# A change to a kernel

A Trainium2 kernel in Tile. Each change is traced through the code before it is run; then its result is given, and at the end why.

## The inputs

The reference program's inputs, by name, type and shape:

~~~text
L0_attn_x: float32 [4, 2048, 256]
L0_attn_w_qkv: float32 [768, 256]
L0_attn_w_out: float32 [256, 256]
L0_ffn_w_router: float32 [8, 256]
L0_ffn_w_gate: float32 [512, 256]
L0_ffn_w_down: float32 [8, 256, 512]
L0_c: float32 [4, 256]
L0_wmod: float32 [256, 1536]
~~~

## The kernel

This version passes the check below.

~~~python
import math
from contextlib import ExitStack
import concourse.bass as bass
import concourse.tile as tile
from concourse import mybir
from concourse.masks import make_block_diagonal, make_identity, make_upper_triangular
from concourse._compat import with_exitstack
F32 = mybir.dt.float32
AF = mybir.ActivationFunctionType
ALU = mybir.AluOpType
AX = mybir.AxisListType
P = 128
NB, L, D = 4, 2048, 256
DH = 16
NE = 8
HID = 512
N = NB * L
CAP = math.ceil(N / NE * 1.25)
G = 512
NT = G // P
GPB = L // G
NH = D // P
HPH = P // DH
NF = HID // P
LN_EPS = 1e-5
DEN_EPS = 1e-6
GATE_EPS = 1e-6
I32 = mybir.dt.int32
SLOTS = NE * CAP
O_GB, O_CW, O_TOK, W = D, 2 * D, 2 * D + NE, 2 * D + NE + 4
FAR = 65536.0
TPE = CAP // P
BLOCKS = [(i, min(4, TPE - i)) for i in range(0, TPE, 4)]
@with_exitstack
def adaln_block(ctx: ExitStack, tc, x, wqkvT, woutT, wrT, wgT, wdT, cT, wmod, out):
    nc = tc.nc
    PSUM = bass.MemoryType.PSUM
    const = ctx.enter_context(tc.tile_pool(name="const", bufs=1))
    ps = ctx.enter_context(tc.tile_pool(name="ps", bufs=2, space=PSUM))
    tokens = ctx.enter_context(ExitStack())
    xpool = tokens.enter_context(tc.tile_pool(name="xpool", bufs=4))
    def bank(name):
        return ps.tile([P, 512], F32, tag="bank", name=name)
    xg = x.rearrange("(g j p) d -> g p j d", p=P, j=NT)
    og = out.rearrange("(g j p) d -> g p j d", p=P, j=NT)
    xs = {}
    def load_x(g):
        xs[g] = xpool.tile([P, NT, D], F32, tag="x", name=f"x_{g}")
        nc.sync.dma_start(xs[g], xg[g])
    ident = const.tile([P, P], F32, name="ident")
    make_identity(nc, ident)
    tri = const.tile([P, P], F32, name="tri")
    make_upper_triangular(nc, tri, 1.0, diag=True)
    bd = const.tile([P, P], F32, name="bd")
    make_block_diagonal(nc, bd, DH)
    ones = const.tile([P, P], F32, name="ones")
    nc.gpsimd.memset(ones, 1.0)
    ones_g = const.tile([P, G], F32, name="ones_g")
    nc.gpsimd.memset(ones_g, 1.0)
    hsel = const.tile([P, HPH], F32, name="hsel")
    nc.gpsimd.memset(hsel, 1.0)
    nc.gpsimd.affine_select(
        out=hsel, in_=hsel, compare_op=ALU.is_ge, fill=0.0, base=0,
        pattern=[[-DH, HPH]], channel_multiplier=1,
    )
    nc.gpsimd.affine_select(
        out=hsel, in_=hsel, compare_op=ALU.is_ge, fill=0.0, base=DH - 1,
        pattern=[[DH, HPH]], channel_multiplier=-1,
    )
    par = const.tile([P, 2], F32, name="par")
    for q in range(2):
        nc.vector.tensor_reduce(par[:, q : q + 1], hsel[:, q::2], AX.X, ALU.add)
    tri8 = const.tile([P, NE, NE], F32, name="tri8")
    nc.gpsimd.memset(tri8, 1.0)
    nc.gpsimd.affine_select(
        out=tri8, in_=tri8, compare_op=ALU.is_gt, fill=0.0, base=0,
        pattern=[[1, NE], [-1, NE]], channel_multiplier=0,
    )
    hpick = const.tile([P, NH, 32], F32, name="hpick")
    nc.gpsimd.memset(hpick, 0.0)
    for h in range(NH):
        nc.gpsimd.tensor_copy(hpick[:, h, h * HPH : (h + 1) * HPH], hsel)
    spread = const.tile([P, NT, NH * HPH, DH], F32, name="spread")
    nc.gpsimd.memset(spread, 1.0)
    for j in range(NT):
        for s in (1, -1):
            nc.gpsimd.affine_select(
                out=spread[:, j], in_=spread[:, j], compare_op=ALU.is_ge, fill=0.0, base=-32 * j * s,
                pattern=[[-s, NH * HPH], [0, DH]], channel_multiplier=s,
            )
    mhalf = const.tile([P, NT], F32, name="mhalf")
    nc.gpsimd.memset(mhalf, -0.5)
    vpads = []
    for i in range(2):
        vp = const.tile([P, NT, D // 32, 3, DH], F32, name=f"vpad{i}")
        nc.vector.memset(vp, 0.0)
        vpads.append(vp)
    slots = tc.dram_tile([SLOTS, W], F32, name="slots")
    free = const.tile([P, W], F32, name="free")
    nc.gpsimd.memset(free, 0.0)
    nc.gpsimd.memset(free[:, O_TOK : O_TOK + 1], FAR)
    tok0 = const.tile([P, NT], F32, name="tok0")
    nc.gpsimd.iota(tok0, pattern=[[P, NT]], base=0, channel_multiplier=1, allow_small_or_imprecise_dtypes=True)
    eoff = const.tile([P, NE], F32, name="eoff")
    nc.gpsimd.iota(eoff, pattern=[[CAP, NE]], base=-1, channel_multiplier=0, allow_small_or_imprecise_dtypes=True)
    wqkv_sb = const.tile([P, NH, 3 * D], F32, name="wqkv_sb")
    wout_sb = const.tile([P, NH, D], F32, name="wout_sb")
    wr_sb = const.tile([P, NH, NE], F32, name="wr_sb")
    wg_sb = const.tile([P, NH, HID], F32, name="wg_sb")
    wr32 = const.tile([P, NH, 32], F32, name="wr32")
    nc.gpsimd.memset(wr32, 0.0)
    modc = const.tile([P, 4, NH, NB], F32, name="modc")
    gab = const.tile([P, NB, 2, D], F32, name="gab")
    scb = const.tile([P, NB, 2, D], F32, name="scb")
    with tc.tile_pool(name="setup", bufs=1) as sp:
        c_sb = sp.tile([P, NH, NB], F32, name="c_sb")
        wmod_sb = sp.tile([P, NH, 6 * D], F32, name="wmod_sb")
        nc.scalar.dma_start(c_sb, cT.rearrange("(k p) b -> p k b", p=P))
        nc.scalar.dma_start(wmod_sb, wmod.rearrange("(k p) m -> p k m", p=P))
        load_x(0)
        nc.scalar.dma_start(wqkv_sb, wqkvT.rearrange("(k p) m -> p k m", p=P))
        nc.scalar.dma_start(wout_sb, woutT.rearrange("(k p) m -> p k m", p=P))
        nc.scalar.dma_start(wr_sb, wrT.rearrange("(k p) m -> p k m", p=P))
        nc.scalar.dma_start(wg_sb, wgT.rearrange("(k p) m -> p k m", p=P))
        load_x(1)
        th = sp.tile([P, NH, NB], F32, name="th_c")
        nc.scalar.activation(th, c_sb, AF.Tanh, scale=0.5)
        sc = sp.tile([P, NH, NB], F32, name="sc")
        nc.vector.scalar_tensor_tensor(sc, th, 1.0, c_sb, ALU.add, ALU.mult)
        nc.vector.tensor_scalar(sc, sc, 0.5, None, ALU.mult)
        sc_rep = sp.tile([P, NH * NB, P], F32, name="sc_rep")
        nc.vector.tensor_copy(
            sc_rep, sc.rearrange("p k b -> p (k b)").unsqueeze(2).to_broadcast([P, NH * NB, P])
        )
        pc = bank("pc")
        for i, m in enumerate((0, 1, 3, 4)):
            for h in range(NH):
                o = (i * NH + h) * NB
                for k in range(NH):
                    nc.tensor.matmul(
                        pc[:, o : o + NB],
                        wmod_sb[:, k, m * D + h * P : m * D + (h + 1) * P],
                        sc[:, k, :],
                        start=(k == 0),
                        stop=(k == NH - 1),
                    )
        nc.vector.tensor_copy(modc.rearrange("p a h b -> p (a h b)"), pc[:, : 4 * NH * NB])
        nc.vector.tensor_scalar(modc[:, 1::2], modc[:, 1::2], 1.0, None, ALU.add)
        nc.gpsimd.tensor_copy(wr32[:, :, :NE], wr_sb)
        for b in range(NB):
            pg = bank(f"pg_{b}")
            for i, m in enumerate((2, 5)):
                for k in range(NH):
                    nc.tensor.matmul(
                        pg[:, i * D : (i + 1) * D],
                        sc_rep[:, k * NB + b, :],
                        wmod_sb[:, k, m * D : (m + 1) * D],
                        start=(k == 0),
                        stop=(k == NH - 1),
                    )
            sgn = sp.tile([P, 2 * D], F32, tag="sgn", name=f"sgn_{b}")
            nc.vector.tensor_scalar(sgn, pg, 0.0, 2.0, ALU.is_ge, ALU.mult)
            neg = sp.tile([P, 2 * D], F32, tag="neg", name=f"neg_{b}")
            nc.vector.tensor_scalar(neg, pg, -1.0, 0.25, ALU.mult, ALU.max)
            nc.vector.tensor_tensor(neg, neg, pg, ALU.max)
            nc.vector.scalar_tensor_tensor(
                gab[:, b].rearrange("p a d -> p (a d)"), sgn, -1.0, neg, ALU.add, ALU.mult
            )
            pg = bank(f"pg2_{b}")
            for i, m in enumerate((3, 4)):
                for k in range(NH):
                    nc.tensor.matmul(
                        pg[:, i * D : (i + 1) * D],
                        sc_rep[:, k * NB + b, :],
                        wmod_sb[:, k, m * D : (m + 1) * D],
                        start=(k == 0),
                        stop=(k == NH - 1),
                    )
            nc.vector.tensor_copy(scb[:, b, 0, :], pg[:, :D])
            nc.vector.tensor_scalar(scb[:, b, 1, :], pg[:, D:], 1.0, None, ALU.add)
    ps_sc = tokens.enter_context(tc.tile_pool(name="ps_sc", bufs=1, space=PSUM))
    ps_o = tokens.enter_context(tc.tile_pool(name="ps_o", bufs=1, space=PSUM))
    ps_st = tokens.enter_context(tc.tile_pool(name="ps_st", bufs=1, space=PSUM))
    w1 = tokens.enter_context(tc.tile_pool(name="w1", bufs=1))
    w2 = tokens.enter_context(tc.tile_pool(name="w2", bufs=2))
    w4 = tokens.enter_context(tc.tile_pool(name="w4", bufs=4))
    small = tokens.enter_context(tc.tile_pool(name="small", bufs=2))
    hrows = []
    for i in range(2):
        hr = w1.tile([P, NT, W], F32, name=f"hrow{i}")
        nc.gpsimd.memset(hr[:, :, O_TOK:], 0.0)
        hrows.append(hr)
    def after(later, earlier):
        for e in earlier:
            tc.add_manual_dep(
                later.ins, e.ins.name, mybir.DependencyInfo(mybir.DependencyClass.Sync, mybir.DependencyReason.DATA),
                reason="rows in DRAM",
            )
    def apart(inst, group, join=True):
        tc.declare_no_dep(inst.ins, group=group, query=mybir.DependencyQuery.ANY_SYNC, reason="different rows")
        if join:
            tc.add_to_no_dep_group(group, inst.ins)
    G_ = {}
    def stats(g, which, j, src):
        if j == 0:
            G_[f"st{which}"] = small.tile([P, NT, 6], F32, tag=f"st{which}", name=f"st{which}_{g}")
        nc.vector.bn_stats(G_[f"st{which}"][:, j, :], src[:, j, :])
    def spread_of(g, which):
        n = f"{which}_{g}"
        st = G_.pop(f"st{which}")
        mv = small.tile([P, NT, 2], F32, tag=f"mv{which}", name=f"mv{n}")
        for j in range(NT):
            nc.vector.bn_aggr(mv[:, j, :], st[:, j, :])
        ve = small.tile([P, NT], F32, tag=f"ve{which}", name=f"ve{n}")
        nc.vector.tensor_scalar(ve, mv[:, :, 1], LN_EPS, None, ALU.add)
        rstd = small.tile([P, NT], F32, tag=f"rstd{which}", name=f"rstd{n}")
        nc.gpsimd.tensor_tensor(rstd, ve, mhalf, ALU.pow)
        G_["mr", which] = mv, rstd
    def normalise(g, which, src):
        n = f"{which}_{g}"
        mv, rstd = G_.pop(("mr", which))
        nmr = small.tile([P, NT], F32, tag=f"nmr{which}", name=f"nmr{n}")
        nc.vector.scalar_tensor_tensor(nmr, mv[:, :, 0], -1.0, rstd, ALU.mult, ALU.mult)
        xn = w1.tile([P, NT, D], F32, tag=f"xn{which}", name=f"xn{n}")
        for j in range(NT):
            nc.scalar.activation(
                xn[:, j, :], src[:, j, :], AF.Identity, bias=nmr[:, j : j + 1], scale=rstd[:, j : j + 1]
            )
        G_[f"xn{which}", g] = xn
    def to_features(g, which, m):
        b = g // GPB
        xn = G_.pop((f"xn{which}", g))
        hT = w1.tile([P, NH, G], F32, tag=f"hT{which}", name=f"hT{which}_{g}")
        for h in range(NH):
            pt = bank(f"pt{which}_{g}_{h}")
            for j in range(NT):
                nc.tensor.transpose(pt[:, j * P : (j + 1) * P], xn[:, j, h * P : (h + 1) * P], ident)
            nc.scalar.activation(
                hT[:, h, :], pt, AF.Identity,
                bias=modc[:, m, h, b : b + 1], scale=modc[:, m + 1, h, b : b + 1],
            )
        G_[f"hT{which}", g] = hT
    def project(g, name, h, o, bufs):
        if h == 0:
            G_[name, g] = w2.tile([P, NH, G], F32, tag=name, name=f"{name}_{g}", bufs=bufs)
        hT, dst = G_["hTa", g], G_[name, g]
        pq = bank(f"p{name}_{g}_{h}")
        for k in range(NH):
            nc.tensor.matmul(
                pq, wqkv_sb[:, k, o + h * P : o + (h + 1) * P], hT[:, k, :], start=(k == 0), stop=(k == NH - 1)
            )
        ex = w2.tile([P, G], F32, tag="ex", name=f"ex{name}_{g}_{h}")
        nc.scalar.activation(ex, pq, AF.Exp)
        re = w2.tile([P, G], F32, tag="re", name=f"re{name}_{g}_{h}")
        nc.scalar.activation(re, pq, AF.Relu)
        nc.vector.scalar_tensor_tensor(dst[:, h, :], ex, 1.0, re, ALU.min, ALU.add)
    def values(g, j):
        hT, vp = G_["hTa", g], vpads[g % 2]
        pv = bank(f"pv_{g}_{j}")
        for i in range(2):
            for k in range(NH):
                nc.tensor.matmul(
                    pv[:, i * D : (i + 1) * D],
                    hT[:, k, (j + i) * P : (j + i + 1) * P],
                    wqkv_sb[:, k, 2 * D : 3 * D],
                    start=(k == 0),
                    stop=(k == NH - 1),
                )
        for i in range(2):
            nc.scalar.copy(
                vp[:, j + i, :, 0::2, :],
                pv[:, i * D : (i + 1) * D].rearrange("p (a q e) -> p a q e", q=2, e=DH),
            )
    def keys_by_token(g):
        kT = G_["k", g]
        kk = G_["kk", g] = w2.tile([P, NT, NH, P], F32, tag="kk", name=f"kk_{g}")
        for j in range(0, NT, 2):
            pk = bank(f"pk_{g}_{j}")
            for i in range(2):
                for h in range(NH):
                    nc.tensor.transpose(
                        pk[:, (i * NH + h) * P : (i * NH + h + 1) * P],
                        kT[:, h, (j + i) * P : (j + i + 1) * P],
                        ident,
                    )
            nc.scalar.copy(kk[:, j : j + 2].rearrange("p j h s -> p (j h s)"), pk)
    def running_keys(g):
        kT = G_["k", g]
        zc = w2.tile([P, NH, G], F32, tag="zc", name=f"zc_{g}")
        for h in range(NH):
            nc.vector.tensor_tensor_scan(
                zc[:, h, :], ones_g, kT[:, h, :],
                0.0 if g % GPB == 0 else G_["zc", g - 1][:, h, G - 1 : G],
                ALU.mult, ALU.add,
            )
        G_["zc", g] = zc
        G_.pop(("zc", g - 1), None)
    def times_keys(g, h):
        if h == 0:
            G_["zq", g] = w1.tile([P, NH, G], F32, tag="zq", name=f"zq_{g}")
        nc.gpsimd.tensor_tensor(G_["zq", g][:, h, :], G_["zc", g][:, h, :], G_["q", g][:, h, :], ALU.mult)
    def denominators(g):
        zq = G_.pop(("zq", g))
        pd = bank(f"pd_{g}")
        for h in range(NH):
            for j in range(NT):
                nc.tensor.matmul(
                    pd[32 * j : 32 * j + 32, :P], hpick[:, h, :], zq[:, h, j * P : (j + 1) * P],
                    start=(h == 0), stop=(h == NH - 1),
                )
        den = small.tile([P, P], F32, tag="den", name=f"den_{g}")
        nc.vector.tensor_scalar(den, pd[:, :P], DEN_EPS, None, ALU.max)
        rden = small.tile([P, P], F32, tag="rden", name=f"rden_{g}")
        nc.vector.reciprocal(rden, den)
        G_["rden", g] = rden
    def scaled_q(g):
        rden, qT = G_.pop(("rden", g)), G_.pop(("q", g))
        qs = w2.tile([P, NH, G], F32, tag="qs", name=f"qs_{g}")
        qeo = w2.tile([P, NH, 2, G], F32, tag="qeo", name=f"qeo_{g}")
        for h in range(NH):
            pr = bank(f"pr_{g}_{h}")
            for j in range(NT):
                nc.tensor.matmul(
                    pr[:, j * P : (j + 1) * P],
                    spread[:, j, h * HPH : (h + 1) * HPH, :].rearrange("p a e -> p (a e)"), rden,
                    start=True, stop=True,
                )
            nc.vector.tensor_tensor(qs[:, h, :], qT[:, h, :], pr, ALU.mult)
            for q in range(2):
                nc.scalar.activation(qeo[:, h, q, :], qs[:, h, :], AF.Copy, scale=par[:, q : q + 1])
        G_["qs", g], G_["qeo", g] = qs, qeo
    def scores(g, j):
        kT, qeo = G_["k", g], G_["qeo", g]
        cols = slice(j * P, (j + 1) * P)
        psc = ps_sc.tile([P, 4, NH, 2, P], F32, tag="psc", name=f"psc_{g}_{j}")
        for h in range(NH):
            for a in range(4):
                r = 32 * a
                nc.tensor.matmul(
                    psc[:, a, h], kT[r : r + 32, h, cols], qeo[r : r + 32, h, :, cols],
                    start=True, stop=True,
                )
        for m in range(2):
            at = w4.tile([P, 2 * NH * 2, P], F32, tag="at", name=f"at_{g}_{j}_{m}")
            masked = nc.vector.tensor_tensor(
                at,
                psc[:, 2 * m : 2 * m + 2].rearrange("p i h q t -> p (i h q) t"),
                tri.unsqueeze(1).to_broadcast([P, 2 * NH * 2, P]),
                ALU.mult,
            )
            G_["at", g, j, m] = at.rearrange("p (i h q) t -> p i h q t", i=2, h=NH)
        return masked
    def keep_state(g, j):
        if g % GPB == 0 and j == 0:
            G_["s_acc"] = w1.tile([P, NH, P], F32, tag="s_acc", name=f"s_acc_{g}")
        pst, vp, s_acc = ps_st.tile([P, 512], F32, tag="pst", name=f"pst_{g}_{j}"), vpads[g % 2], G_["s_acc"]
        for h in range(NH):
            nc.tensor.matmul(
                pst[:, h * P : (h + 1) * P], G_["kk", g][:, j, h, :], vp[:, j, h * 4 : h * 4 + 4, 0::2, :],
                start=True, stop=True,
            )
        flat = s_acc.rearrange("p h e -> p (h e)")
        if g % GPB == 0 and j == 0:
            nc.vector.tensor_copy(flat, pst[:, : NH * P])
        else:
            nc.vector.tensor_tensor(flat, flat, pst[:, : NH * P], ALU.add)
        s_msk = w2.tile([P, NH, P], F32, tag="s_msk", name=f"s_msk_{g}_{j}")
        nc.gpsimd.tensor_tensor(s_msk, s_acc, bd.unsqueeze(1).to_broadcast([P, NH, P]), ALU.mult)
        G_["s_new"] = s_msk
    def from_state(g, j):
        po = G_["po", g, j] = ps_o.tile([P, 512], F32, tag="po", name=f"po_{g}_{j}")
        if g % GPB == 0 and j == 0:
            return
        for h in range(NH):
            nc.tensor.matmul(
                po[:, h * P : (h + 1) * P], G_["s_old"][:, h, :], G_["qs", g][:, h, j * P : (j + 1) * P],
                start=(h == 0), stop=False,
            )
    def attend(g, j):
        po, vp = G_.pop(("po", g, j)), vpads[g % 2]
        att = [G_.pop(("at", g, j, m)) for m in range(2)]
        first = g % GPB == 0 and j == 0
        for h in range(NH):
            for q in range(2):
                for a in range(4):
                    nc.tensor.matmul(
                        po[32 * a : 32 * a + 32, h * P : (h + 1) * P],
                        vp[:, j, h * 4 + a, q : q + 2, :],
                        att[a // 2][:, a % 2, h, q, :],
                        start=(first and q == 0),
                        stop=(q == 1 and (first or h == NH - 1)),
                    )
        oT = w2.tile([P, NH, P], F32, tag="oT", name=f"oT_{g}_{j}")
        nc.scalar.copy(oT.rearrange("p h t -> p (h t)"), po[:, : NH * P])
        G_["oT", g, j] = oT
    def project_out(g, j):
        b = g // GPB
        if g % GPB == 0 and j == 0:
            wob = G_["wob"] = w1.tile([P, NH, D], F32, tag="wob", name=f"wob_{g}")
            for h in range(NH):
                nc.gpsimd.tensor_tensor(wob[:, h, :], wout_sb[:, h, :], gab[:, b, 0, :], ALU.mult)
        oT, xt = G_.pop(("oT", g, j)), xs[g]
        pw = bank(f"pw_{g}_{j}")
        for h in range(NH):
            nc.tensor.matmul(pw[:, :D], oT[:, h, :], G_["wob"][:, h, :], start=(h == 0), stop=(h == NH - 1))
        nc.vector.tensor_tensor(xt[:, j, :], xt[:, j, :], pw[:, :D], ALU.add)
        stats(g, "m", j, xt)
    to_slots, added = [], []
    def second_norm(g):
        b = g // GPB
        xt = xs[g]
        added.append(nc.sync.dma_start(og[g], xt))
        hr = hrows[g % 2]
        if g % GPB < 2:
            nc.gpsimd.tensor_copy(
                hr[:, :, O_GB : O_GB + D], gab[:, b, 1, :].unsqueeze(1).to_broadcast([P, NT, D])
            )
        nc.gpsimd.tensor_scalar(hr[:, :, O_TOK], tok0, float(g * G), None, ALU.add)
    def row_inputs(g, j):
        b = g // GPB
        h2 = hrows[g % 2][:, j, :D]
        nc.gpsimd.tensor_tensor(h2, G_["xm", g][:, j, :], scb[:, b, 1, :], ALU.mult)
        nc.gpsimd.tensor_tensor(h2, h2, scb[:, b, 0, :], ALU.add)
    def logits(g):
        hT = G_.pop(("hTm", g))
        pl = bank(f"pl_{g}")
        for k in range(NH):
            for j in range(NT):
                nc.tensor.matmul(
                    pl[32 * j : 32 * j + 32, :P], wr32[:, k, :], hT[:, k, j * P : (j + 1) * P],
                    start=(k == 0), stop=(k == NH - 1),
                )
        lgT = small.tile([P, P], F32, tag="lgT", name=f"lgT_{g}")
        nc.scalar.copy(lgT, pl[:, :P])
        G_["lgT", g] = lgT
    state = {}
    def ranks(g):
        lt = bank(f"lt_{g}")
        nc.tensor.transpose(lt[:, :P], G_.pop(("lgT", g)), ident)
        lg = lt[:, :P].rearrange("p (j e) -> p j e", j=NT)[:, :, :NE]
        def wide(t):
            return t.unsqueeze(2).to_broadcast([P, NT, NE])
        mx = small.tile([P, NT], F32, tag="mx", name=f"mx_{g}")
        nc.vector.tensor_reduce(mx, lg, AX.X, ALU.max)
        gt_ = small.tile([P, NT, NE], F32, tag="gates", name=f"gates_{g}")
        nc.vector.tensor_tensor(gt_, lg, wide(mx), ALU.subtract)
        nc.scalar.activation(gt_, gt_, AF.Exp)
        sm = small.tile([P, NT], F32, tag="sm", name=f"sm_{g}")
        nc.vector.tensor_reduce(sm, gt_, AX.X, ALU.add)
        nc.vector.reciprocal(sm, sm)
        nc.vector.tensor_tensor(gt_, gt_, wide(sm), ALU.mult)
        shape = [P, NT, NE, NE]
        other = gt_.unsqueeze(2).to_broadcast(shape)
        own = gt_.unsqueeze(3).to_broadcast(shape)
        ahead = small.tile(shape, F32, tag="ahead", name=f"ahead_{g}")
        nc.vector.tensor_tensor(ahead, other, own, ALU.is_gt)
        tie = small.tile(shape, F32, tag="tie", name=f"tie_{g}")
        nc.vector.tensor_tensor(tie, other, own, ALU.is_equal)
        nc.vector.tensor_tensor(tie, tie, tri8.unsqueeze(1).to_broadcast(shape), ALU.mult)
        nc.vector.tensor_tensor(ahead, ahead, tie, ALU.add)
        mask = small.tile([P, NT, NE], F32, tag="mask", name=f"mask_{g}")
        rank = small.tile([P, NT, NE], F32, tag="rank", name=f"rank_{g}")
        nc.vector.tensor_reduce(rank, ahead, AX.X, ALU.add)
        nc.vector.tensor_scalar(mask, rank, 1.5, None, ALU.is_lt)
        cnt = small.tile([P, NT + 1, NE], F32, tag="cnt", name=f"cnt_{g}")
        if g == 0:
            nc.gpsimd.memset(cnt[:, 0, :], 0.0)
        else:
            nc.gpsimd.tensor_copy(cnt[:, 0, :], state["cnt"][:, NT, :])
        for j in range(NT):
            nc.gpsimd.tensor_tensor(cnt[:, j + 1, :], cnt[:, j, :], mask[:, j, :], ALU.add)
        state["cnt"] = cnt
        G_["route", g] = gt_, mask, rank, cnt
    def dispatch(g):
        gt_, mask, rank, cnt = G_.pop(("route", g))
        hr = hrows[g % 2]
        def wide(t):
            return t.unsqueeze(2).to_broadcast([P, NT, NE])
        pp = bank(f"pp_{g}")
        nc.tensor.matmul(
            pp[:, : NT * NE], tri, mask.rearrange("p j e -> p (j e)"), start=True, stop=False
        )
        nc.tensor.matmul(
            pp[:, : NT * NE], ones, cnt[:, :NT, :].rearrange("p j e -> p (j e)"), start=False, stop=True
        )
        flat = gt_.rearrange("p j e -> p (j e)")
        slot = small.tile([P, NT, NE], F32, tag="slot", name=f"slot_{g}")
        sflat = slot.rearrange("p j e -> p (j e)")
        nc.vector.tensor_scalar(sflat, pp[:, : NT * NE], float(CAP) + 0.5, FAR, ALU.is_gt, ALU.mult)
        nc.vector.tensor_tensor(sflat, sflat, pp[:, : NT * NE], ALU.add)
        nc.vector.tensor_tensor(slot, slot, eoff.unsqueeze(1).to_broadcast([P, NT, NE]), ALU.add)
        keep = small.tile([P, NT, NE], F32, tag="keep", name=f"keep_{g}")
        kflat = keep.rearrange("p j e -> p (j e)")
        nc.vector.scalar_tensor_tensor(
            kflat, pp[:, : NT * NE], float(CAP) + 0.5, mask.rearrange("p j e -> p (j e)"), ALU.is_lt, ALU.mult
        )
        nc.vector.tensor_tensor(flat, flat, kflat, ALU.mult)
        s2 = small.tile([P, NT], F32, tag="s2", name=f"s2_{g}")
        nc.vector.tensor_reduce(s2, gt_, AX.X, ALU.add)
        nc.vector.tensor_scalar(s2, s2, GATE_EPS, None, ALU.add)
        nc.vector.reciprocal(s2, s2)
        nc.vector.scalar_tensor_tensor(
            hr[:, :, O_CW : O_CW + NE], gt_, 0.5, wide(s2), ALU.mult, ALU.mult
        )
        idx = small.tile([P, 2, NT], I32, tag="idx", name=f"idx_{g}")
        sel = small.tile([P, NT, NE], F32, tag="sel", name=f"sel_{g}")
        own_slot = small.tile([P, 2, NT], F32, tag="own_slot", name=f"own_slot_{g}")
        for c in range(2):
            nc.vector.scalar_tensor_tensor(sel, rank, float(c), slot, ALU.is_equal, ALU.mult)
            nc.vector.tensor_reduce(own_slot[:, c, :], sel, AX.X, ALU.add)
        nc.vector.tensor_copy(idx, own_slot)
        G_["idx", g] = idx
    def free_slots(i, then):
        for e in range(NE):
            at = e * CAP + i * P
            init = nc.sync.dma_start(slots[at : at + P, :], free)
            apart(init, "to_slots", join=False)
            after(init, [then])
    def send(g, j):
        idx, hr = G_["idx", g], hrows[g % 2]
        for c in range(2):
            row = nc.gpsimd.indirect_dma_start(
                out=slots[:, :],
                out_offset=bass.IndirectOffsetOnAxis(ap=idx[:, c, j : j + 1], axis=0),
                in_=hr[:, j, :],
                in_offset=None,
                bounds_check=SLOTS - 1,
                oob_is_err=False,
            )
            apart(row, "to_slots")
            to_slots.append(row)
    rows, wds = {}, {}
    def load_rows(e):
        wds[e] = e3.tile([P, NF, D], F32, tag="wd", name=f"wd_{e}", bufs=3)
        nc.scalar.dma_start(wds[e], wdT[:, e * D : (e + 1) * D].rearrange("(f p) d -> p f d", p=P))
        rows[e] = []
        for i, n in BLOCKS:
            r = e3.tile([P, 4, W], F32, tag="rows", name=f"rows_{e}_{i}")
            at = e * CAP + i * P
            load = nc.sync.dma_start(
                r[:, :n, :], slots[at : at + n * P, :].rearrange("(j p) w -> p j w", p=P)
            )
            after(load, to_slots)
            rows[e].append(r)
    def expert(e):
        xc = xcs[e % 2]
        toks = []
        for (i, n), r in zip(BLOCKS, rows[e]):
            tok = e6.tile([P, 4], I32, tag="tok", name=f"tok_{e}_{i}")
            nc.vector.tensor_copy(tok[:, :n], r[:, :n, O_TOK])
            toks.append(tok)
            for j in range(n):
                got = nc.gpsimd.indirect_dma_start(
                    out=xc[:, i + j, :],
                    out_offset=None,
                    in_=out[:, :],
                    in_offset=bass.IndirectOffsetOnAxis(ap=tok[:, j : j + 1], axis=0),
                    bounds_check=N - 1,
                    oob_is_err=False,
                )
                after(got, added)
        added.clear()
        for (i, n), r, tok in zip(BLOCKS, rows.pop(e), toks):
            m = n * P
            hT = e2.tile([P, NH, G], F32, tag="hT", name=f"hTe_{e}_{i}")
            for h in range(NH):
                pt = bank(f"pte_{e}_{i}_{h}")
                for j in range(n):
                    nc.tensor.transpose(pt[:, j * P : (j + 1) * P], r[:, j, h * P : (h + 1) * P], ident)
                nc.scalar.copy(hT[:, h, :m], pt[:, :m])
            hid = e2.tile([P, NF, G], F32, tag="hid", name=f"hid_{e}_{i}")
            for f in range(NF):
                ph = mbank(f"ph_{e}_{i}_{f}")
                for k in range(NH):
                    nc.tensor.matmul(
                        ph[:, :m],
                        wg_sb[:, k, f * P : (f + 1) * P],
                        hT[:, k, :m],
                        start=(k == 0),
                        stop=(k == NH - 1),
                    )
                th = e2.tile([P, G], F32, tag="th", name=f"th_{e}_{i}_{f}")
                nc.scalar.activation(th[:, :m], ph[:, :m], AF.Tanh, scale=0.5)
                nc.vector.scalar_tensor_tensor(hid[:, f, :m], th[:, :m], 1.0, ph[:, :m], ALU.add, ALU.mult)
            pe = ps_e.tile([P, 4, D], F32, tag="psc", name=f"pe_{e}_{i}")
            y = e2.tile([P, 4, D], F32, tag="y", name=f"y_{e}_{i}")
            for j in range(n):
                for f in range(NF):
                    nc.tensor.matmul(
                        pe[:, j, :],
                        hid[:, f, j * P : (j + 1) * P],
                        wds[e][:, f, :],
                        start=(f == 0),
                        stop=(f == NF - 1),
                    )
                nc.vector.scalar_tensor_tensor(
                    y[:, j, :], pe[:, j, :], r[:, j, O_CW + e : O_CW + e + 1], r[:, j, O_GB : O_GB + D],
                    ALU.mult, ALU.mult,
                )
                nc.vector.tensor_tensor(y[:, j, :], y[:, j, :], xc[:, i + j, :], ALU.add)
                put = nc.gpsimd.indirect_dma_start(
                    out=out[:, :],
                    out_offset=bass.IndirectOffsetOnAxis(ap=tok[:, j : j + 1], axis=0),
                    in_=y[:, j, :],
                    in_offset=None,
                    bounds_check=N - 1,
                    oob_is_err=False,
                )
                apart(put, f"expert_{e}")
                added.append(put)
    NG = N // G
    ET = mybir.EngineType
    with tc.manual_schedule(engines={ET.PE, ET.Activation, ET.DVE}):
        for g in range(2):
            for j in range(NT):
                stats(g, "a", j, xs[g])
            spread_of(g, "a")
            normalise(g, "a", xs[g])
            to_features(g, "a", 0)
            if g == 0:
                load_x(2)
                for h in range(NH):
                    project(0, "k", h, D, 2)
                running_keys(0)
                for h in range(NH):
                    project(0, "q", h, 0, 1)
                    times_keys(0, h)
                values(0, 0)
                values(0, 2)
                denominators(0)
                keys_by_token(0)
                scaled_q(0)
        last = None
        for s in range((NG + 2) * NT):
            g, j = divmod(s, NT)
            nxt = g + 1 if g + 1 < NG else None
            nrm = g + 2 if g + 2 < NG else None
            prv = g - 1 if 0 <= g - 1 < NG else None
            old = g - 2 if g >= 2 else None
            def done(last=last):
                if last is not None:
                    project_out(*last)
                    if last[1] == NT - 1:
                        second_norm(last[0])
            if g < NG:
                masked = scores(g, j)
                if 2 <= s < TPE + 2:
                    free_slots(s - 2, masked)
            if last is not None:
                attend(*last)
            if nxt is not None and j == 2:
                denominators(nxt)
            if prv is not None and j == 3:
                logits(prv)
            if g < NG and not (g % GPB == GPB - 1 and j == NT - 1):
                keep_state(g, j)
            if j == 0:
                if nxt is not None:
                    project(nxt, "k", 0, D, 2)
                done()
                if nxt is not None:
                    project(nxt, "k", 1, D, 2)
                    project(nxt, "q", 0, 0, 1)
                if prv is not None:
                    spread_of(prv, "m")
                if old is not None:
                    dispatch(old)
                if nxt is not None:
                    running_keys(nxt)
                    times_keys(nxt, 0)
            elif j == 1:
                if nxt is not None:
                    project(nxt, "q", 1, 0, 1)
                    times_keys(nxt, 1)
                if prv is not None:
                    normalise(prv, "m", xs[prv])
                    G_["xm", prv] = G_["xnm", prv]
                done()
                if nxt is not None:
                    values(nxt, 0)
                if nrm is not None:
                    for i in range(NT):
                        stats(nrm, "a", i, xs[nrm])
                    spread_of(nrm, "a")
                if g + 3 < NG:
                    load_x(g + 3)
            elif j == 2:
                if nxt is not None:
                    values(nxt, 2)
                done()
                if prv is not None:
                    to_features(prv, "m", 2)
                if nrm is not None:
                    normalise(nrm, "a", xs[nrm])
                if nxt is not None:
                    scaled_q(nxt)
            else:
                if nxt is not None:
                    keys_by_token(nxt)
                done()
                if nrm is not None:
                    to_features(nrm, "a", 0)
                if prv is not None:
                    ranks(prv)
                    xs.pop(prv)
            if old is not None:
                send(old, j)
            if prv is not None and j >= 1:
                for i in {1: (0,), 2: (1, 2), 3: (3,)}[j]:
                    row_inputs(prv, i)
            last = None
            if g < NG:
                from_state(g, j)
                G_["s_old"] = G_.get("s_new")
                last = (g, j)
    tokens.close()
    ps_m = ctx.enter_context(tc.tile_pool(name="ps_m", bufs=2, space=PSUM))
    ps_e = ctx.enter_context(tc.tile_pool(name="ps_e", bufs=2, space=PSUM))
    def mbank(name):
        return ps_m.tile([P, 512], F32, tag="mbank", name=name)
    e2 = ctx.enter_context(tc.tile_pool(name="e2", bufs=2))
    e3 = ctx.enter_context(tc.tile_pool(name="e3", bufs=5))
    e6 = ctx.enter_context(tc.tile_pool(name="e6", bufs=6))
    xcs = []
    for i in range(2):
        xc = e2.tile([P, TPE, D], F32, tag=f"xc{i}", name=f"xc{i}", bufs=1)
        nc.vector.memset(xc, 0.0)
        xcs.append(xc)
    load_rows(0)
    for e in range(NE):
        if e + 1 < NE:
            load_rows(e + 1)
        expert(e)
def kernel(L0_attn_x, L0_attn_w_qkv, L0_attn_w_out, L0_ffn_w_router, L0_ffn_w_gate, L0_ffn_w_down, L0_c, L0_wmod):
    import numpy as np
    import concourse.bacc as bacc
    from concourse.bass_utils import run_bass_kernel_spmd
    def arr(a):
        return np.ascontiguousarray(np.asarray(a))
    ins = {
        "x": arr(L0_attn_x).reshape(N, D),
        "wqkvT": arr(np.asarray(L0_attn_w_qkv).T),
        "woutT": arr(np.asarray(L0_attn_w_out).T),
        "wrT": arr(np.asarray(L0_ffn_w_router).T),
        "wgT": arr(np.asarray(L0_ffn_w_gate).T),
        "wdT": arr(np.asarray(L0_ffn_w_down).transpose(2, 0, 1)).reshape(HID, NE * D),
        "cT": arr(np.asarray(L0_c).T),
        "wmod": arr(L0_wmod),
    }
    nc = bacc.Bacc("TRN2", target_bir_lowering=False, num_devices=1)
    aps = [
        nc.dram_tensor(f"in_{name}_dram", a.shape, mybir.dt.from_np(a.dtype), kind="ExternalInput").ap()
        for name, a in ins.items()
    ]
    o = nc.dram_tensor("out_0_dram", (N, D), F32, kind="ExternalOutput").ap()
    with tile.TileContext(nc) as tc:
        adaln_block(tc, *aps, o)
    r = run_bass_kernel_spmd(nc, [{f"in_{n}_dram": a for n, a in ins.items()}], core_ids=[0])
    return r.results[0]["out_0_dram"].reshape(NB, L, D)
~~~

## The check

Each version is built for the chip and then run in the instruction-level simulator with its race detector on. The run must end, and the outputs must be finite and agree with the reference within bounds. A version can fail by a data race, a semaphore race, a deadlock, NaN or inf, wrong values, a read of memory that it has not written, or a refusal by the build. The simulator fills memory that was never written with NaN and refuses most reads of bytes that still belong to an earlier tile. Tile gives a tile its slot at its first write; tiles of one tag take their slots in the order in which the code first writes them, while other ready work may be reordered; a deadlock over slots is found when the kernel is built.

## Change 1, to the kernel above

~~~diff
--- before.py
+++ after.py
@@ -471,18 +471,23 @@
             nc.gpsimd.tensor_tensor(cnt[:, j + 1, :], cnt[:, j, :], mask[:, j, :], ALU.add)
         state["cnt"] = cnt
         G_["route", g] = gt_, mask, rank, cnt
-    def dispatch(g):
-        gt_, mask, rank, cnt = G_.pop(("route", g))
-        hr = hrows[g % 2]
-        def wide(t):
-            return t.unsqueeze(2).to_broadcast([P, NT, NE])
-        pp = bank(f"pp_{g}")
+    def positions(g):
+        gt_, mask, rank, cnt = G_["route", g]
+        pp = G_["pp"] = bank(f"pp_{g}")
         nc.tensor.matmul(
             pp[:, : NT * NE], tri, mask.rearrange("p j e -> p (j e)"), start=True, stop=False
         )
         nc.tensor.matmul(
             pp[:, : NT * NE], ones, cnt[:, :NT, :].rearrange("p j e -> p (j e)"), start=False, stop=True
         )
+        pos = small.tile([P, NT * NE], F32, tag="pos", name=f"pos_{g}")
+        nc.scalar.copy(pos, pp[:, : NT * NE])
+        G_["pos"] = pos
+    def dispatch(g):
+        gt_, mask, rank, cnt = G_.pop(("route", g))
+        hr, pp = hrows[g % 2], G_.pop("pos")
+        def wide(t):
+            return t.unsqueeze(2).to_broadcast([P, NT, NE])
         flat = gt_.rearrange("p j e -> p (j e)")
         slot = small.tile([P, NT, NE], F32, tag="slot", name=f"slot_{g}")
         sflat = slot.rearrange("p j e -> p (j e)")
@@ -610,17 +615,19 @@
                 added.append(put)
     NG = N // G
     ET = mybir.EngineType
-    with tc.manual_schedule(engines={ET.PE, ET.Activation, ET.DVE}):
-        for g in range(2):
+    with tc.manual_schedule(engines={ET.PE, ET.Activation, ET.DVE, ET.Pool}):
+        for g in range(3):
+            if g == 1:
+                load_x(2)
             for j in range(NT):
                 stats(g, "a", j, xs[g])
             spread_of(g, "a")
-            normalise(g, "a", xs[g])
-            to_features(g, "a", 0)
+            if g < 2:
+                normalise(g, "a", xs[g])
+                to_features(g, "a", 0)
+                for h in range(NH):
+                    project(g, "k", h, D, 2)
             if g == 0:
-                load_x(2)
-                for h in range(NH):
-                    project(0, "k", h, D, 2)
                 running_keys(0)
                 for h in range(NH):
                     project(0, "q", h, 0, 1)
@@ -655,58 +662,61 @@
             if g < NG and not (g % GPB == GPB - 1 and j == NT - 1):
                 keep_state(g, j)
             if j == 0:
+                if nrm is not None:
+                    normalise(nrm, "a", xs[nrm])
                 if nxt is not None:
-                    project(nxt, "k", 0, D, 2)
+                    project(nxt, "q", 0, 0, 1)
                 done()
                 if nxt is not None:
-                    project(nxt, "k", 1, D, 2)
-                    project(nxt, "q", 0, 0, 1)
+                    project(nxt, "q", 1, 0, 1)
+                    running_keys(nxt)
+                    for h in range(NH):
+                        times_keys(nxt, h)
                 if prv is not None:
                     spread_of(prv, "m")
                 if old is not None:
-                    dispatch(old)
-                if nxt is not None:
-                    running_keys(nxt)
-                    times_keys(nxt, 0)
+                    positions(old)
             elif j == 1:
                 if nxt is not None:
-                    project(nxt, "q", 1, 0, 1)
-                    times_keys(nxt, 1)
+                    keys_by_token(nxt)
+                done()
+                if nrm is not None:
+                    to_features(nrm, "a", 0)
+                if nxt is not None:
+                    values(nxt, 0)
                 if prv is not None:
                     normalise(prv, "m", xs[prv])
                     G_["xm", prv] = G_["xnm", prv]
-                done()
-                if nxt is not None:
-                    values(nxt, 0)
-                if nrm is not None:
-                    for i in range(NT):
-                        stats(nrm, "a", i, xs[nrm])
-                    spread_of(nrm, "a")
+                    xs.pop(prv)
                 if g + 3 < NG:
                     load_x(g + 3)
+                if old is not None:
+                    dispatch(old)
             elif j == 2:
                 if nxt is not None:
                     values(nxt, 2)
                 done()
                 if prv is not None:
                     to_features(prv, "m", 2)
-                if nrm is not None:
-                    normalise(nrm, "a", xs[nrm])
                 if nxt is not None:
                     scaled_q(nxt)
+                if g + 3 < NG:
+                    for i in range(NT):
+                        stats(g + 3, "a", i, xs[g + 3])
+                    spread_of(g + 3, "a")
             else:
-                if nxt is not None:
-                    keys_by_token(nxt)
+                if nrm is not None:
+                    project(nrm, "k", 0, D, 2)
                 done()
                 if nrm is not None:
-                    to_features(nrm, "a", 0)
+                    project(nrm, "k", 1, D, 2)
                 if prv is not None:
                     ranks(prv)
-                    xs.pop(prv)
-            if old is not None:
-                send(old, j)
+            if old is not None and j >= 1:
+                for i in {1: (0,), 2: (1, 2), 3: (3,)}[j]:
+                    send(old, i)
             if prv is not None and j >= 1:
-                for i in {1: (0,), 2: (1, 2), 3: (3,)}[j]:
+                for i in {1: (0,), 2: (1,), 3: (2, 3)}[j]:
                     row_inputs(prv, i)
             last = None
             if g < NG:
~~~

### Trace

1. The diff, hunk by hunk.
 - `dispatch` is split. `positions(g)` runs the two prefix matmuls into a `"bank"` tile and ACT copies 32 columns to a new `small` tile with tag `pos`. `dispatch` takes `G_.pop("pos")` under the name `pp`.
 - `manual_schedule` gains `ET.Pool`, so Pool also keeps written order.
 - The prologue runs `range(3)`. `load_x(2)` moves to g == 1, `stats`/`spread_of` cover g = 2, and k of groups 0 and 1 is projected there.
 - j == 0: `normalise(nrm)`, both q projections of `nxt`, `running_keys`, both `times_keys`, and `positions(old)`.
 - j == 1: `keys_by_token(nxt)`, `done()`, `to_features(nrm)`, `values(nxt, 0)`, `normalise(prv, "m")`, `xs.pop`, `load_x(g + 3)`, `dispatch(old)`.
 - j == 2: `values(nxt, 2)`, `done()`, `to_features(prv, "m", 2)`, `scaled_q(nxt)`, and stats of g + 3.
 - j == 3: k projections of `nrm` around `done()`, then `ranks(prv)`.
 - `send` and `row_inputs` trips are shifted.

2. `positions`/`dispatch`. `ranks(prv)` at j = 3 of trip g sets `G_["route", g-1]`. At j = 0 of trip g+1 that group is `old`; `positions` reads it and sets `G_["pos"]`, and j = 1 pops it. The operands inside `dispatch` are `[P, 32]` SBUF tiles of the same shape as `pp[:, : NT * NE]`, which VectorE may read. ACT reads PSUM and writes SBUF, which is legal. `pos` costs 128 bytes per buffer. The leftover `G_["pp"]` is never read. This hunk holds.

3. Keys without a group number: does `G_["mr", "a"]` get overwritten? The prologue does spread 0, normalise 0, spread 1, normalise 1, spread 2. Trip 0 pops group 2 at j = 0, then spreads group 3 at j = 2; trip 1 pops group 3. In the middle, trip 7 pops group 9 and spreads group 10. The last spread is group 15 in trip 12, popped in trip 13 (`nrm` = 15). One set per pop throughout.

4. The `x` slots (`bufs=4`). In trip 1, j = 1, `load_x(4)` needs the slot of x_0. Its readers are `project_out(0, 3)` and the store in `second_norm(0)` at j = 0, and `normalise(0, "m")`, written just before `load_x`. All precede it. `row_inputs` reads `G_["xm", prv]`, which is the `xnm` tile, so `xs.pop(prv)` loses nothing.

5. `k` has two buffers. k_{g+2} is first written at j = 3 of trip g. The readers of k_g are `scores(g, 3)` at the top of that step, plus `running_keys(g)` and `keys_by_token(g)` in earlier trips. No reader is left behind the write. `q` has one buffer: q_{g+1} is written at j = 0, and q_g was last read by `scaled_q(g)` at j = 2 of the trip before.

6. `xna` has one buffer. xn_{g+2} is written at j = 0 of trip g, while xn_{g+1} was transposed by `to_features` at j = 1 of trip g-1 (group 1 in the prologue). The order is sound.

7. `hTa`: is the earlier group still needed when the next one is written? The allocation is `hT = w1.tile([P, NH, G], F32, tag=f"hT{which}", ...)` with no `bufs` argument, and `w1` is `bufs=1`. So hTa_{g+2} has the slot of hTa_{g+1}, and its first write must follow every reader of hTa_{g+1}. Those readers are `project(nxt, "q", ...)` at j = 0, the earlier k projections, and `values(nxt, 0)` and `values(nxt, 2)`, which take `hT = G_["hTa", g]`. In the earlier order `to_features(nrm, "a", 0)` stood at j == 3, after both `values` calls. Now it stands at j == 1, in front of `values(nxt, 0)` and a whole step in front of `values(nxt, 2)`.

8. The first trip, g = 0, j = 1, with `nxt` = 1 and `nrm` = 2. The prologue left hTa_1 in the slot; q of group 1 has been projected from it. PE order is: transposes into `pta_2_0`, transposes into `pta_2_1`, then the matmuls of `pv_1_0`. ACT order is: `nc.scalar.activation(hT[:, 0, :], pta_2_0, ...)`, the same for h = 1, then the copies out of `pv_1_0`. The first of those activations is the first write of hTa_2. It waits for the release of hTa_1, hence for the matmuls of `values(1, 0)` and `values(1, 2)`.

9. Could PE run ahead and satisfy that wait? `ps` is `bufs=2` for tag `"bank"`. `pta_2_0` and `pta_2_1` hold both banks, and `pv_1_0` needs the bank of `pta_2_0`. That bank is released by the activation that reads it, which is the very instruction waiting for `pv_1_0`. The cycle is ACT write of hTa_2 → matmuls of `values(1, 0)` → release of `pta_2_0` → ACT write of hTa_2.

10. Could the scheduler reorder out of it? PE and ACT are both in the set given to `manual_schedule`, so written order stands on them. Even with another bank, `values(1, 2)` sits behind `denominators(1)` in PE order, whose `pd_1` needs one of the banks of `pta_2_0`, `pta_2_1` and `pv_1_0`; these are emptied by the blocked activation or behind it on ACT, the `nc.scalar.copy` out of `pv_1_0` included. Written order stands on ACT, so that copy cannot pass. Nothing in the diff gives `hTa` a second buffer.

11. The prologue's own `hTa` reuse: hTa_1 is written in pass g = 1, after pass 0 has issued `values(0, 0)` and `values(0, 2)`. That one closes, so the first stall is trip 0 of the main loop.

12. Remaining places. `send(old, 0)` starts at j = 1, after `dispatch(old)` has set `G_["idx", old]`, and `send(old, 3)` at j = 3 precedes the next `second_norm` that refills that `hrows` buffer. `row_inputs` at j = 3 reads `xnm` before the next trip rewrites it. `vpads[(g+1) % 2]` is rewritten at j = 1, after `attend(g-1, 3)` at j = 0. On Pool, `times_keys` needs only `zc` and `q`, both issued before it. None fails ahead of step 9.

13. Weighing: one fault, certain on every schedule that keeps written PE and ACT order. The single `hTa` slot is asked for before its last readers are issued, with both banks held behind it. The forecast is a slot deadlock, most likely reported while the kernel is built.

Verdict before the run: it deadlocks (chance of passing: 3 in 100).

### Result

The version deadlocked.

~~~text
DeadlockException: Deadlock detected!
Tile x_4_970 (needed by I-971, InstDMACopy from kernel.py::49) is waiting for a slot of tag 'x' of pool 'xpool' (bufs=4); all of that tag's slots are held by x_0_140, x_1_146, x_2_407, x_3_604.
Tile hTa_2_584 (needed by I-590, InstActivation from kernel.py::238) is waiting for a slot of tag 'hTa' of pool 'w1' (bufs=1); all of that tag's slots are held by hTa_1_430.
Tile pv_1_0_597 (needed by I-598, InstMatmult from kernel.py::262) is waiting for a slot of tag 'bank' of pool 'ps' (bufs=2); all of that tag's slots are held by pta_2_0_585, pta_2_1_591.
If the tiles on a line above must be live at the same time, raise bufs= for their tag or give some of them another tag.
  line 766, in kernel: with tile.TileContext(nc) as tc:
~~~

## Trying a fix

Step 9 found this cycle. The message's `hTa_2_584` waits for `hTa_1_430`, and `pv_1_0_597` waits behind `pta_2_0_585` and `pta_2_1_591`; `x_4_970` is held behind them. The moved `to_features(nrm, "a", 0)` must follow both `values` calls; `j == 2` permits that and still precedes the k projections.

~~~diff
--- before.py
+++ after.py
@@ -681,6 +681,4 @@
                     keys_by_token(nxt)
                 done()
-                if nrm is not None:
-                    to_features(nrm, "a", 0)
                 if nxt is not None:
                     values(nxt, 0)
@@ -697,4 +695,6 @@
                     values(nxt, 2)
                 done()
+                if nrm is not None:
+                    to_features(nrm, "a", 0)
                 if prv is not None:
                     to_features(prv, "m", 2)
~~~

Every reader of `hTa_1` is now issued before the first write of `hTa_2`, so the single slot is released without needing a later instruction. The k projections at j = 3 still find the new features, and `xna` is read before its rewrite in the next trip. No SBUF or PSUM is added. The remaining risk is a hidden fault in the written Pool order or the `x` slots; a recount finds none, since `x_0` is last read before `load_x(4)`. Chance of passing: 90 in 100.

The patched version passed the check.

The run confirms that issuing `to_features(nrm, "a", 0)` after both `values` calls cures the build's deadlock and exposes no second fault in the check; the patched version was not run on a chip. It gives up one step of lead, from j == 1 to j == 2, and keeps the rest of the change. A second `hTa` buffer, 4096 bytes per partition, is another place to mend, but no run tested it.

## Why change 1 failed

The rule comes from the code: `hT = w1.tile([P, NH, G], F32, tag=f"hT{which}", ...)` draws on `w1` with `bufs=1`, so a group's features can be written only after the last reader of the group before. The original kernel was protected because `to_features(nrm, "a", 0)` stood at j == 3, after `values(nxt, 0)` at j == 1 and `values(nxt, 2)` at j == 2. Change 1 put it in front of both, and its transposes hold both `"bank"` slots until the blocked activations run, so the last readers cannot run either.

On a chip. The build stops while the instructions are being ordered, so no program exists and nothing reaches a chip.

The trace in hindsight. The forecast of a deadlock was right. Steps 7 to 9 decided it, and they hold.

Step 12 is false in "`times_keys` needs only `zc` and `q`": `times_keys` also takes the single `zq` slot of `w1`. That slot is free by then, because `denominators(g)` reads zq_g one trip earlier, so the conclusion there stands.

The result agrees with step 10 that the scheduler does not reorder out of the cycle. The trace did not forecast the x_4 line. Step 4's order of readers agrees with the code, and the later readers of x_0, such as `project_out(0, 3)`, are written behind the stalled instructions, so that line is a consequence of the stall. The patched version passed with the `x` loads where change 1 put them.

To carry over. Issuing all those reads before the write is a sure way to meet this.
